# Reordered step schedule of the hypergraph layer, with the mid-layer split and the residual work divided into separate steps

A Trainium2 kernel in raw Bass, reviewed for correctness before it was run.

## The reference

~~~python
import numpy as np
import jax
import jax.numpy as jnp
def _softmax(x, axis=-1):
    return jax.nn.softmax(x, axis=axis)
def _gelu(x):
    return jax.nn.gelu(x, approximate=True)
def _silu(x):
    return jax.nn.silu(x)
def _sigmoid(x):
    return jax.nn.sigmoid(x)
def _layernorm(x, axis=-1, eps=1e-5):
    m = jnp.mean(x, axis=axis, keepdims=True)
    v = jnp.var(x, axis=axis, keepdims=True)
    return (x - m) / jnp.sqrt(v + eps)
def _scatter_add(tgt, idx, src, axis=0):
    return tgt.at[idx].add(src)
def _segment_sum(src, seg, n):
    return jax.ops.segment_sum(src, seg, n)
kernel_name = 'mk_adj_preln_d4_adj_512_411138'
def setup_inputs(seed: int = 0):
    np.random.seed(seed)
    _w = jnp.asarray
    def _rec_inputs():
        import jax
        import jax.numpy as jnp
        _gk = jax.random.key(seed)
        x = 7.22e-05 + 1 * jax.random.normal(jax.random.fold_in(_gk, 1), (128, 64, 512), jnp.float32)
        _w = (1.0 + jnp.arange(64, dtype=jnp.float32)) ** -0.5
        _w = _w / _w.mean()
        _pij = jnp.clip(0.0625 * _w[:, None] * _w[None, :], 0.0, 1.0)
        _a = jax.random.uniform(jax.random.fold_in(_gk, 2), (128, 64, 64)) < _pij
        _a = jnp.logical_or(_a, jnp.swapaxes(_a, -1, -2))
        _a = jnp.logical_or(_a, jnp.eye(64, dtype=bool))
        _af = _a.astype(jnp.float32)
        _af = _af * jax.random.uniform(jax.random.fold_in(_gk, 3), (128, 64, 64), jnp.float32, 0.05, 1)
        adj = _af
        return x, adj
    x, adj = _rec_inputs()
    def _L0_gnn_setup():
        import jax, jax.numpy as jnp
        import numpy as np
        EPS_LN = 1e-05
        def hypergraph_conv(x, adj, W, b):
            N, C, _ = adj.shape
            H = (adj != 0).astype(x.dtype)
            w = adj.reshape(N, -1)[:, :C]
            xw = jnp.einsum('ncd,hd->nch', x, W)
            Dn = jnp.einsum('nce,ne->nc', H, w)
            Dn = jnp.where(Dn > 0, 1.0 / Dn, 0.0)
            Be = H.sum(axis=1)
            Be = jnp.where(Be > 0, 1.0 / Be, 0.0)
            m = Be[:, :, None] * jnp.einsum('nce,nch->neh', H, xw)
            out = Dn[:, :, None] * jnp.einsum('nce,neh->nch', H, m)
            return out + b
        def layer_norm(x, g, b):
            mu = jnp.mean(x, axis=-1, keepdims=True)
            var = jnp.var(x, axis=-1, keepdims=True)
            return (x - mu) * jax.lax.rsqrt(var + EPS_LN) * g + b
        key = jax.random.key(seed)
        ks = jax.random.split(key, 4)
        N, C, Din, Dh, Dout = (16, 1024, 512, 1024, 512)
        x = jax.random.normal(ks[0], (N, C, Din), dtype=jnp.float32)
        adj = jax.random.uniform(ks[1], (N, C, C), dtype=jnp.float32, minval=0.1, maxval=1.0)
        W1 = jax.random.normal(ks[2], (Dh, Din), dtype=jnp.float32) * (1.0 / np.sqrt(Din))
        b1 = jnp.zeros((Dh,), dtype=jnp.float32)
        gamma = jnp.ones((Dh,), dtype=jnp.float32)
        beta = jnp.zeros((Dh,), dtype=jnp.float32)
        W2 = jax.random.normal(ks[3], (Dout, Dh), dtype=jnp.float32) * (1.0 / np.sqrt(Dh))
        b2 = jnp.zeros((Dout,), dtype=jnp.float32)
        return {'x': x, 'adj': adj, 'W1': W1, 'b1': b1, 'gamma': gamma, 'beta': beta, 'W2': W2, 'b2': b2}
    _L0_gnn_all = _L0_gnn_setup()
    _L0_gnn_in = {k: v for k, v in _L0_gnn_all.items() if k in ('W1', 'b1', 'gamma', 'beta', 'W2', 'b2', )}
    del _L0_gnn_all
    def _L1_gnn_setup():
        import jax, jax.numpy as jnp
        import numpy as np
        B, N, F_IN, F_HID, F_OUT = (32, 1024, 512, 512, 512)
        def _gcn_layer(x, adj, W, b):
            support = jnp.einsum('bnf,fh->bnh', x, W)
            return jnp.einsum('bnm,bmh->bnh', adj, support) + b
        key = jax.random.key(seed)
        ks = jax.random.split(key, 8)
        def xavier(k, fan_in, fan_out):
            bound = float(np.sqrt(6.0 / (fan_in + fan_out)))
            return jax.random.uniform(k, (fan_in, fan_out), jnp.float32, -bound, bound)
        return {'batch_graph': jax.random.normal(ks[0], (B, N, F_IN), jnp.float32), 'adj': jax.random.uniform(ks[1], (B, N, N), jnp.float32), 'W1': xavier(ks[2], F_IN, F_HID), 'b1': jnp.zeros((F_HID,), jnp.float32), 'W2': xavier(ks[3], F_HID, F_HID), 'b2': jnp.zeros((F_HID,), jnp.float32), 'W3': xavier(ks[4], F_HID, F_OUT), 'b3': jnp.zeros((F_OUT,), jnp.float32)}
    _L1_gnn_all = _L1_gnn_setup()
    _L1_gnn_in = {k: v for k, v in _L1_gnn_all.items() if k in ('W1', 'b1', 'W2', 'b2', 'W3', 'b3', )}
    del _L1_gnn_all
    def _L2_gnn_setup():
        import jax, jax.numpy as jnp
        import numpy as np
        B, N, DIN, DOUT, K = (4, 2048, 512, 512, 3)
        key = jax.random.key(seed)
        ks = jax.random.split(key, 8)
        X = jax.random.normal(ks[0], (B, N, DIN), dtype=jnp.float32)
        A = jax.random.uniform(ks[1], (B, N, N), dtype=jnp.float32)
        Wv = jax.random.normal(ks[2], (DIN, DOUT), dtype=jnp.float32) * 0.02
        bv = jax.random.normal(ks[3], (DOUT,), dtype=jnp.float32) * 0.02
        aw = jax.random.normal(ks[4], (2 * DOUT, 1), dtype=jnp.float32) * 0.05
        ab = jax.random.normal(ks[5], (1,), dtype=jnp.float32) * 0.05
        Wk = jax.random.normal(ks[6], (K, DIN, DOUT), dtype=jnp.float32) * 0.02
        bk = jax.random.normal(ks[7], (K, DOUT), dtype=jnp.float32) * 0.02
        return {'X': X, 'A': A, 'Wv': Wv, 'bv': bv, 'aw': aw, 'ab': ab, 'Wk': Wk, 'bk': bk}
    _L2_gnn_all = _L2_gnn_setup()
    _L2_gnn_in = {k: v for k, v in _L2_gnn_all.items() if k in ('Wv', 'bv', 'aw', 'ab', 'Wk', 'bk', )}
    del _L2_gnn_all
    def _L3_gnn_setup():
        import jax, jax.numpy as jnp
        import numpy as np
        EPS = 1e-06
        key = jax.random.key(seed)
        k1, k2, k3 = jax.random.split(key, 3)
        B, N, F, O = (8, 4096, 512, 512)
        x = jax.random.normal(k1, (B, N, F), dtype=jnp.float32)
        adj = jax.random.uniform(k2, (B, N, N), dtype=jnp.float32)
        W = jax.random.normal(k3, (O, 2 * F), dtype=jnp.float32) * (1.0 / np.sqrt(2 * F))
        return {'x': x, 'adj': adj, 'W': W}
    _L3_gnn_all = _L3_gnn_setup()
    _L3_gnn_in = {k: v for k, v in _L3_gnn_all.items() if k in ('W', )}
    del _L3_gnn_all
    return {
        "x": x,
        "adj": adj,
        "L0_gnn_W1": _L0_gnn_in["W1"],
        "L0_gnn_b1": _L0_gnn_in["b1"],
        "L0_gnn_gamma": _L0_gnn_in["gamma"],
        "L0_gnn_beta": _L0_gnn_in["beta"],
        "L0_gnn_W2": _L0_gnn_in["W2"],
        "L0_gnn_b2": _L0_gnn_in["b2"],
        "L1_gnn_W1": _L1_gnn_in["W1"],
        "L1_gnn_b1": _L1_gnn_in["b1"],
        "L1_gnn_W2": _L1_gnn_in["W2"],
        "L1_gnn_b2": _L1_gnn_in["b2"],
        "L1_gnn_W3": _L1_gnn_in["W3"],
        "L1_gnn_b3": _L1_gnn_in["b3"],
        "L2_gnn_Wv": _L2_gnn_in["Wv"],
        "L2_gnn_bv": _L2_gnn_in["bv"],
        "L2_gnn_aw": _L2_gnn_in["aw"],
        "L2_gnn_ab": _L2_gnn_in["ab"],
        "L2_gnn_Wk": _L2_gnn_in["Wk"],
        "L2_gnn_bk": _L2_gnn_in["bk"],
        "L3_gnn_W": _L3_gnn_in["W"],
    }
def reference(x, adj, L0_gnn_W1, L0_gnn_b1, L0_gnn_gamma, L0_gnn_beta, L0_gnn_W2, L0_gnn_b2, L1_gnn_W1, L1_gnn_b1, L1_gnn_W2, L1_gnn_b2, L1_gnn_W3, L1_gnn_b3, L2_gnn_Wv, L2_gnn_bv, L2_gnn_aw, L2_gnn_ab, L2_gnn_Wk, L2_gnn_bk, L3_gnn_W):
    import jax
    import jax.numpy as jnp
    def _L0_gnn_ref(x, adj, W1, b1, gamma, beta, W2, b2):
        import jax, jax.numpy as jnp
        import numpy as np
        EPS_LN = 1e-05
        def hypergraph_conv(x, adj, W, b):
            N, C, _ = adj.shape
            H = (adj != 0).astype(x.dtype)
            w = adj.reshape(N, -1)[:, :C]
            xw = jnp.einsum('ncd,hd->nch', x, W)
            Dn = jnp.einsum('nce,ne->nc', H, w)
            Dn = jnp.where(Dn > 0, 1.0 / Dn, 0.0)
            Be = H.sum(axis=1)
            Be = jnp.where(Be > 0, 1.0 / Be, 0.0)
            m = Be[:, :, None] * jnp.einsum('nce,nch->neh', H, xw)
            out = Dn[:, :, None] * jnp.einsum('nce,neh->nch', H, m)
            return out + b
        def layer_norm(x, g, b):
            mu = jnp.mean(x, axis=-1, keepdims=True)
            var = jnp.var(x, axis=-1, keepdims=True)
            return (x - mu) * jax.lax.rsqrt(var + EPS_LN) * g + b
        h = jax.nn.relu(hypergraph_conv(x, adj, W1, b1))
        h = layer_norm(h, gamma, beta)
        y = hypergraph_conv(h, adj, W2, b2)
        return y + x
    def _L1_gnn_ref(batch_graph, adj, W1, b1, W2, b2, W3, b3):
        import jax, jax.numpy as jnp
        import numpy as np
        B, N, F_IN, F_HID, F_OUT = (32, 1024, 512, 512, 512)
        def _gcn_layer(x, adj, W, b):
            support = jnp.einsum('bnf,fh->bnh', x, W)
            return jnp.einsum('bnm,bmh->bnh', adj, support) + b
        x = jax.nn.relu(_gcn_layer(batch_graph, adj, W1, b1))
        x = jax.nn.relu(_gcn_layer(x, adj, W2, b2))
        out = _gcn_layer(x, adj, W3, b3)
        return out
    def _L2_gnn_ref(X, A, Wv, bv, aw, ab, Wk, bk):
        import jax, jax.numpy as jnp
        import numpy as np
        B, N, DIN, DOUT, K = (4, 2048, 512, 512, 3)
        d = Wv.shape[1]
        Xw = X @ Wv + bv
        sj = Xw @ aw[:d, 0]
        si = Xw @ aw[d:, 0]
        e = jax.nn.leaky_relu(sj[:, None, :] + si[:, :, None] + ab[0], negative_slope=0.2)
        alpha_matrix = A * jnp.exp(e)
        transition = alpha_matrix / (jnp.sum(alpha_matrix, axis=-1, keepdims=True) + 1e-12)
        H = jnp.zeros(X.shape[:-1] + (d,), dtype=X.dtype)
        Xk = X
        for k in range(Wk.shape[0]):
            H = H + Xk @ Wk[k] + bk[k]
            Xk = jnp.einsum('bij,bjd->bid', transition, Xk)
        return jax.nn.relu(H)
    def _L3_gnn_ref(x, adj, W):
        import jax, jax.numpy as jnp
        import numpy as np
        EPS = 1e-06
        deg = jnp.sum(adj, axis=-1, keepdims=True)
        agg = jnp.einsum('bij,bjf->bif', adj, x) / jnp.maximum(deg, EPS)
        cat = jnp.concatenate([x, agg], axis=2)
        out = jnp.einsum('bnf,of->bno', cat, W)
        return jax.nn.relu(out)
    h = jnp.maximum(_layernorm(x, axis=-1), 0.0)
    x = x + _L0_gnn_ref(h, adj, L0_gnn_W1, L0_gnn_b1, L0_gnn_gamma, L0_gnn_beta, L0_gnn_W2, L0_gnn_b2)
    h = jnp.maximum(_layernorm(x, axis=-1), 0.0)
    x = x + _L1_gnn_ref(h, adj, L1_gnn_W1, L1_gnn_b1, L1_gnn_W2, L1_gnn_b2, L1_gnn_W3, L1_gnn_b3)
    h = jnp.maximum(_layernorm(x, axis=-1), 0.0)
    x = x + _L2_gnn_ref(h, adj, L2_gnn_Wv, L2_gnn_bv, L2_gnn_aw, L2_gnn_ab, L2_gnn_Wk, L2_gnn_bk)
    h = jnp.maximum(_layernorm(x, axis=-1), 0.0)
    x = x + _L3_gnn_ref(h, adj, L3_gnn_W)
    return x
_drawn_inputs = setup_inputs
def setup_inputs(seed=0):
    import zlib
    import numpy as np
    out = dict(_drawn_inputs(seed))
    spreads = {'L0_gnn_b1': (0.0, 0.1),
     'L0_gnn_gamma': (1.0, 0.2),
     'L0_gnn_beta': (0.0, 0.1),
     'L0_gnn_b2': (0.0, 0.284),
     'L1_gnn_b1': (0.0, 0.336),
     'L1_gnn_b2': (0.0, 0.8),
     'L1_gnn_b3': (0.0, 2.0)}
    factors = {'L2_gnn_Wv': 8.0,
     'L2_gnn_bv': 64.0,
     'L2_gnn_aw': 8.0,
     'L2_gnn_Wk': 8.0,
     'L2_gnn_bk': 64.0,
     'L3_gnn_W': 8.0}
    for name, (base, spread) in spreads.items():
        noise = np.random.default_rng([zlib.crc32(name.encode()), seed]).standard_normal(out[name].shape)
        drawn = base * np.exp(spread * noise) if base else spread * noise
        out[name] = jnp.asarray(drawn.astype(out[name].dtype))
    for name, factor in factors.items():
        out[name] = (out[name] * factor).astype(out[name].dtype)
    return out
~~~

## The kernel before

This version passed the check below.

Parts that the change does not touch are left out, as marked.

~~~python
from contextlib import ExitStack
import numpy as np
import concourse.bass as bass
from concourse import mybir
P = 128
SLOTS = 4
F32 = mybir.dt.float32
F32R = mybir.dt.float32r
ALU = mybir.AluOpType
ACT = mybir.ActivationFunctionType
AX_X = mybir.AxisListType.X
EPS_LN = 1e-5
EPS_ALPHA = 1e-12
EPS_DEG = 1e-6
LEAK = 0.2
def order_hyper():
    return [
        ("lin1", 0), ("adj0", 3), ("lin1", 1), ("mid", 0), ("resid", 0), ("lin1", 2), ("mid", 1), ("resid", 1),
        ("lin1", 3), ("mid", 2), ("resid", 2), ("mid", 3), ("resid", 3),
        ("adja", 0), ("adja", 1), ("lina", 0), ("adjb", 0), ("stats_n", 0), ("hprep_n", 0), ("lina", 1), ("adjb", 1),
        ("hprep_n", 1), ("norm_n", 0), ("hprep_n", 2), ("split_n", 0), ("hprep_n", 3), ("linb", 0), ("hyp_n", 0),
        ("adja", 2), ("stats_n", 1), ("norm_n", 1), ("split_n", 1), ("linb", 1), ("hyp_n", 1),
        ("adja", 3), ("lina", 2), ("adjb", 2), ("stats_n", 2), ("norm_n", 2), ("split_n", 2),
        ("lina", 3), ("adjb", 3), ("stats_n", 3), ("linb", 2), ("hyp_n", 2), ("norm_n", 3), ("split_n", 3),
        ("adj0_n", 0), ("linb", 3), ("hyp_n", 3), ("adj0_n", 1), ("adj0_n", 2),
    ]
def order_gcn():
    steps = []
    for c in range(3):
        for t in range(SLOTS):
            if c == 2 and t < 3:
                steps += [("asplit_n", t), ("split_n", t)]
            steps.append((f"lin{c}", t))
            if t == 0:
                steps.append((f"adj{c}", 3))
            else:
                steps.append((f"adj{c + 1}", t - 1) if c < 2 else ("adj0_n", t - 1))
            if c == 0:
                steps.append(("resid", t))
            if c == 1:
                steps += [("stats_n", t)] + ([("norm_n", t - 1)] if t else [])
            if c == 2 and t == 0:
                steps.append(("norm_n", 3))
            if c == 2 and t == 3:
                steps += [("asplit_n", 3), ("split_n", 3)]
    return steps
def order_diffuse():
    return [
        ("lin2", 0), ("tr", 3), ("sj", 0), ("lin2", 1), ("sj", 1), ("tt", 0), ("lin2", 2), ("sj", 2), ("tt", 1),
        ("lin2", 3), ("sj", 3), ("tt", 2), ("lin1", 0), ("resid", 0), ("tt", 3), ("adj1", 0), ("lin1", 1),
        ("adj1", 1), ("resid", 1), ("lin1", 2), ("adj1", 2), ("stats_n", 0), ("resid", 2),
        ("lin1", 3), ("adj1", 3), ("norm_n", 0), ("stats_n", 1), ("resid", 3),
        ("lin0", 0), ("adj0", 0), ("norm_n", 1), ("stats_n", 2), ("lin0", 1), ("adj0", 1), ("tr_n", 0),
        ("norm_n", 2), ("stats_n", 3), ("lin0", 2), ("adj0", 2), ("tr_n", 1), ("norm_n", 3),
        ("lin0", 3), ("adj0", 3), ("tr_n", 2),
    ]
def order_mean():
    return [
        ("wb", 0), ("tr", 3), ("asplit", 0), ("wb", 1), ("asplit", 1), ("resid", 0), ("wb", 2), ("asplit", 2),
        ("resid", 1), ("wb", 3), ("asplit", 3), ("resid", 2), ("resid", 3),
        ("wa", 0), ("stats_n", 0), ("ag", 0), ("norm_n", 0), ("wa", 1), ("stats_n", 1), ("ag", 1), ("norm_n", 1),
        ("tr_n", 0), ("wa", 2), ("stats_n", 2), ("ag", 2), ("norm_n", 2), ("tr_n", 1), ("wa", 3), ("stats_n", 3),
        ("ag", 3), ("norm_n", 3), ("tr_n", 2),
    ]
ORDERS = [order_hyper(), order_gcn(), order_diffuse(), order_mean()]
RENAMED = [{"hprep_n": None, "hyp_n": None}, {"asplit_n": None, "split_n": None, "adj0_n": "tr_n"}, {},
           {"stats_n": None, "norm_n": None, "tr_n": None}]
LAST = [[(ren.get(name, name), t) for name, t in order if ren.get(name, name)] for order, ren in zip(ORDERS, RENAMED)]
LAST[0] = [step for name, t in LAST[0] for step in ([("asplit_n", t)] if name == "split_n" else []) + [(name, t)]]
SPLIT_AFTER = [
    [("lin1", 1), ("lin1", 2), ("lin1", 3), ("adja", 0), ("adja", 1), ("adjb", 0), ("adjb", 1), ("adja", 2),
     ("adja", 3), ("adjb", 2), ("adjb", 3), ("linb", 2)],
    [(f"lin{c}", t) for c in range(3) for t in range(SLOTS)],
    [(f"lin{c}", t) for c in (2, 1) for t in range(SLOTS)],
    [],
]
PLACE = [[0, 1, 2, 3], [4, 5, 0], [3, 2, 1], [4, 5]]
RAW = 4
def graph_stack(nc, x, adj, adj_t, w0a, w0b, gamma_c, b0a, beta_c, b0b, w1, b1, wv_t, bv_c, aw_c, ab, wk, bk, w3_t, out):
    rows, F = x.shape
    N = adj.shape[1]
    HID = w0a.shape[1]
    TILES = rows // P
    GROUPS = TILES // SLOTS
    KB = F // P
    assert 2 * N == P and HID == 2 * F and F == 512 and TILES % SLOTS == 0
    with ExitStack() as ctx:
        def sb(name, shape, dt=F32):
            return ctx.enter_context(nc.sbuf_tensor(name, shape, dt))
        def sem(name):
            return ctx.enter_context(nc.semaphore(name))
# ... lines 92 to 140 left out
        D_SUM, D_POS, D_ZERO, D_SAFE, D_INV, D_OUT, M_SUM, DM_SUM = range(8)
        score = sb("score", [P, 6, SLOTS])
        S_J, S_I, S_IB, S_SUM, S_EPS, S_INV = range(6)
        ps = ctx.enter_context(nc.psum_tensor("ps", [P, SLOTS, 2, F], F32))
# ... lines 145 to 152 left out
        raw_loaded = [sem(f"raw_loaded{i}") for i in range(RAW)]
        s = sems("", "adj_loaded rows_loaded stats moments var_eps rstd norm relu resid split_hi split_lo "
                     "final raw_hi raw_lo raw_scaled cols_loaded vec_loaded b1_loaded pool_const ready spread "
                     "spread_used vec_const vec_out bk_loaded bk_sum")
        s0 = sems("l0_", "inc w_sum w_hi w_lo size_max size_inv size_hi size_lo binc hyp m_hi m_lo d_sum d_pos d_zero d_safe "
                         "d_inv d_out dm_sum adj0 adj0_hi adj0_lo lin1 affine relu2 stats2 moments2 var_eps2 rstd2 "
                         "norm2 rowa_hi rowa_lo adja adja_hi adja_lo rowb_hi rowb_lo adjb adjb_hi adjb_lo linb "
                         "res_b res_beta")
        s1 = sems("l1_", "asplit_hi asplit_lo " + " ".join(
            f"adj{c} adj{c}_hi adj{c}_lo lin{c} bias{c} row{c}_hi row{c}_lo" for c in range(3)))
        s2 = sems("l2_", "s_j s_i s_ib diag tr tr_hi tr_lo lin2 row2_hi row2_lo sj score leak exp alpha s_eps s_inv trans "
                         "tt tt_hi tt_lo adj1 row1_hi row1_lo adj0 biased")
        s3 = sems("l3_", "asplit_hi asplit_lo deg deg_max deg_inv tr tr_hi tr_lo wb row_hi row_lo wa ag scaled summed")
        def n(g, t):
# ... lines 167 to 175 left out
        FULL = GROUPS - 1
# ... lines 177 to 210 left out
        def _(sp):
            def load_x(layer, g, t):
                if layer > 0 or not first(g):
                    sp.wait_ge(s["resid"], nl(layer, g, t) - SLOTS)
                if layer > 0:
                    sp.wait_ge(x_stored[t], 16 * ((layer - 1) * GROUPS + 1) + 16 * g)
# ... lines 217 to 273 left out
        def _(pe):
# ... lines 275 to 297 left out
            def hyper(g, name, t, i):
                if name == "hyp":
# ... lines 300 to 304 left out
                    nc.tensor.matmul(ps[:, t, 0, P:P + 2], inc_t[:, t, :], w_r[:, t, :], start=True, stop=True
                                     ).then_inc(s0["hyp"], 1)
                if name == "adj0":
                    pe.wait_ge(s0["d_sum"], i)
                    pe.wait_ge(s["split_lo"], nl(0, g, t))
                    mix_transposed(t).then_inc(s0["adj0"], 1)
                if name == "lin1":
                    pe.wait_ge(s0["adj0_lo"], i)
                    if first(g):
# ... lines 314 to 316 left out
                    linear(0, t, PLACE[0][0])
                    linear(1, t, PLACE[0][1]).then_inc(s0["lin1"], 1)
                if name == "adja":
                    pe.wait_ge(s0["rowa_lo"], i)
                    mix_transposed(t).then_inc(s0["adja"], 1)
                if name == "lina":
                    pe.wait_ge(s0["adja_lo"], i)
                    linear(1, t, PLACE[0][2], stop=False)
                if name == "adjb":
                    pe.wait_ge(s0["rowb_lo"], i)
                    mix_transposed(t).then_inc(s0["adjb"], 1)
                if name == "linb":
                    pe.wait_ge(s0["adjb_lo"], i)
                    linear(1, t, PLACE[0][3], start=False).then_inc(s0["linb"], 1)
            def gcn(g, name, t, i):
                c = int(name[3])
                if name == "adj0":
                    pe.wait_ge(s["split_lo"], nl(1, g, t))
                    pe.wait_ge(s1["asplit_lo"], i)
                    if first(g):
                        pe.wait_ge(s0["adjb_lo"], n(FULL, t))
                elif name in ("adj1", "adj2"):
                    pe.wait_ge(s1[f"row{c - 1}_lo"], i)
# ... lines 340 to 348 left out
            def diffuse(g, name, t, i):
                if name == "tr":
                    pe.wait_ge(s["norm"], nl(2, g, t))
                    if first(g):
                        pe.wait_ge(s1["adj2_lo"], n(FULL, t))
                    transposes(t).then_inc(s2["tr"], 1)
                if name == "lin2":
# ... lines 356 to 364 left out
                if name == "tt":
                    pe.wait_ge(s2["trans"], i)
                    nc.tensor.transpose(ps[:, t, 0, 0:P], edge(t), ident[:]).then_inc(s2["tt"], 1)
                if name == "lin1":
                    pe.wait_ge(s2["tt_lo"], i)
                    linear(0, t, PLACE[2][1], stop=False)
# ... lines 371 to 373 left out
                if name == "lin0":
                    linear(1, t, PLACE[2][0], stop=False)
                if name == "adj0":
                    pe.wait_ge(s2["row1_lo"], i)
                    mix(1, t, start=False).then_inc(s2["adj0"], 1)
            def mean(g, name, t, i):
                if name == "tr":
# ... lines 381 to 396 left out
            WORK = [(hyper, ("hyp", "adj0", "lin1", "adja", "lina", "adjb", "linb")),
                    (gcn, ("adj0", "adj1", "adj2", "lin0", "lin1", "lin2")),
                    (diffuse, ("tr", "lin2", "sj", "tt", "lin1", "adj1", "lin0", "adj0")),
                    (mean, ("tr", "wb", "wa", "ag"))]
            def body(layer, g, order):
                for name, t in order:
                    L, G = target(layer, g, name)
# ... lines 404 to 416 left out
            for t in range(SLOTS - 1):
                hyper(0, "adj0", t, n(0, t))
            pe.wait_ge(s["vec_out"], 1)
            for j in range(2 * KB):
# ... lines 421 to 429 left out
        def _(act):
            def relu(out_ap, in_ap):
                return nc.scalar.activation(out_ap, in_ap, ACT.Relu)
            def copy(out_ap, in_ap):
                return nc.scalar.activation(out_ap, in_ap, ACT.Copy)
            def split_weights(b):
                place, k, _ = split_blocks[b]
                if BETA0 <= b < block_end[0]:
                    act.wait_ge(s["raw_scaled"], b - BETA0 + 1)
                else:
                    wait_block(act, KB + b)
                copy(w_hi[:, place, k, :], raw[:, (KB + b) % RAW, :]).then_inc(s["raw_hi"], 1)
            def split(layer, g, t):
                act.wait_ge(s["norm"], nl(layer, g, t))
                relu(normed[:, t, :], normed[:, t, :]).then_inc(s["relu"], 1)
                act.wait_ge(s["relu"], nl(layer, g, t))
                if layer == 0 and not first(g):
                    act.wait_ge(s0["adjb"], n(g, t) - SLOTS)
                elif layer == 1 and first(g):
                    act.wait_ge(s0["adjb"], n(FULL, t))
                elif layer == 1:
                    act.wait_ge(s1["adj2"], n(g, t) - SLOTS)
                copy(row_hi[:, t, :], normed[:, t, :]).then_inc(s["split_hi"], 1)
            def hyper(g, name, t, i):
                if name == "split":
                    split(0, g, t)
                if name == "hyp":
                    act.wait_ge(s0["hyp"], i)
                    if not first(g):
                        act.wait_ge(s0["dm_sum"], g)
                    nc.scalar.activation(adj_hi[:, t, :], ps[:, t, 0, 0:P], ACT.Copy,
                                         accum_out=deg[:, M_SUM, t:t + 1]).then_inc(s0["m_hi"], 1)
                if name in ("adj0", "adja", "adjb"):
                    act.wait_ge(s0[name], i)
                    copy(col_hi[:, t, :], ps[:, t, 0, :]).then_inc(s0[name + "_hi"], 1)
                if name == "lin1":
                    act.wait_ge(s0["affine"], i)
                    relu(wide[:, t, :], wide[:, t, :]).then_inc(s0["relu2"], 1)
                if name == "mid":
                    act.wait_ge(s0["norm2"], i)
                    copy(row_hi[:, t, :], wide[:, t, 0:F]).then_inc(s0["rowa_hi"], 1)
                if name == "adja":
                    copy(row_hi[:, t, :], wide[:, t, F:HID]).then_inc(s0["rowb_hi"], 1)
            def gcn(g, name, t, i):
                if name == "split":
                    split(1, g, t)
                if name == "asplit":
                    act.wait_ge(s["adj_loaded"], 32 * (GROUPS + 1) + 32 * g)
                    if first(g):
                        act.wait_ge(s0["adjb"], n(FULL, t))
                    else:
                        act.wait_ge(s1["adj2"], i - SLOTS)
                    copy(adj_hi[:, t, :], adj_in[:, t, :]).then_inc(s1["asplit_hi"], 1)
                if name in ("adj0", "adj1", "adj2"):
                    act.wait_ge(s1[name], i)
                    copy(col_hi[:, t, :], ps[:, t, 0, :]).then_inc(s1[name + "_hi"], 1)
                if name in ("lin0", "lin1"):
                    c = int(name[3])
                    act.wait_ge(s1[f"bias{c}"], i)
                    relu(row_hi[:, t, :], wide[:, t, 0:F]).then_inc(s1[f"row{c}_hi"], 1)
            def diffuse(g, name, t, i):
                if name == "tr":
                    act.wait_ge(s2["tr"], i)
                    relu(col_hi[:, t, :], ps[:, t, 0, :]).then_inc(s2["tr_hi"], 1)
                if name == "lin2":
                    act.wait_ge(s2["lin2"], i)
                    copy(row_hi[:, t, :], ps[:, t, 1, :]).then_inc(s2["row2_hi"], 1)
                if name == "sj":
                    act.wait_ge(s2["leak"], i)
                    nc.scalar.activation(edge(t), edge(t), ACT.Exp).then_inc(s2["exp"], 1)
                if name == "tt":
                    act.wait_ge(s2["tt"], i)
                    copy(adj_hi[:, t, :], ps[:, t, 0, 0:P]).then_inc(s2["tt_hi"], 1)
                if name == "adj1":
                    act.wait_ge(s2["adj1"], i)
                    copy(row_hi[:, t, :], ps[:, t, 0, :]).then_inc(s2["row1_hi"], 1)
            def mean(g, name, t, i):
# ... lines 507 to 512 left out
                if name == "asplit":
                    act.wait_ge(s["adj_loaded"], 32 * (3 * GROUPS + 1) + 32 * g)
                    if first(g):
                        act.wait_ge(s2["adj0"], n(FULL, t))
                    else:
                        act.wait_ge(s3["ag"], i - SLOTS)
                    copy(adj_hi[:, t, :], adj_in[:, t, :]).then_inc(s3["asplit_hi"], 1)
            WORK = [hyper, gcn, diffuse, mean]
            def body(layer, g, order):
                last = isinstance(g, int) and g == GROUPS - 1 and layer < 3
                b = block_end[layer]
                if last:
                    if layer == 1:
                        act.wait_ge(s0["linb"], TILES)
                    if layer == 2:
                        act.wait_ge(s1["lin1"], TILES)
                    start_block(act, KB + b)
                for name, t in order:
                    L, G = target(layer, g, name)
                    WORK[L](G, name.removesuffix("_n"), t, n(G, t))
                    if last and layer == 0 and (name, t) == ("mid", 3):
                        for c in range(2):
                            act.dma_start(b0a_bc[:, c, :], b1[c].to_broadcast([P, F])).then_inc(s["b1_loaded"], 16)
                    if last and (name, t) in SPLIT_AFTER[layer]:
                        if b + 1 < block_end[layer + 1]:
                            start_block(act, KB + b + 1)
                        split_weights(b)
                        b += 1
            for t in range(SLOTS):
                hyper(0, "split", t, n(0, t))
                hyper(0, "hyp", t, n(0, t))
            for t in range(SLOTS - 1):
                hyper(0, "adj0", t, n(0, t))
            for b in range(block_end[0]):
                split_weights(b)
            for layer in range(4):
                groups(act, layer, body)
        @block.vector
        def _(dve):
            V = nc.vector
            def lo_of(out_ap, full, hi):
                return V.tensor_tensor(out_ap, full, f32(hi), ALU.subtract)
            def carry_wait():
                V.memset(consts[:, 3:4], 0.0)
            def statistics(layer, g, t):
                dve.wait_ge(x_loaded[t], 16 * (layer * GROUPS + 1) + 16 * g)
                V.bn_stats(stats[:, t, 0:6], x_in[:, t, :]).then_inc(s["stats"], 1)
                dve.wait_ge(s["stats"], nl(layer, g, t))
                carry_wait()
                V.bn_aggr(moments[:, t, :], stats[:, t, 0:6]).then_inc(s["moments"], 1)
            def normalise(layer, g, t):
                dve.wait_ge(s["rstd"], nl(layer, g, t))
                i = n(g, t)
                if layer == 0 and not first(g):
                    dve.wait_ge(s0["res_b"], i - SLOTS)
                if layer == 1 and first(g):
                    dve.wait_ge(s0["res_b"], n(FULL, t))
                if layer == 1 and not first(g) or layer == 2 and first(g):
                    dve.wait_ge(s["split_lo"], nl(layer, g, t) - SLOTS)
                if layer == 2 and not first(g):
                    dve.wait_ge(s2["tr"], i - SLOTS)
                if layer == 3:
                    dve.wait_ge(s2["tr"] if first(g) else s3["tr"], n(FULL, t) if first(g) else i - SLOTS)
                V.tensor_scalar(normed[:, t, :], x_in[:, t, :], moments[:, t, 0:1], rstd[:, t:t + 1],
                                ALU.subtract, ALU.mult).then_inc(s["norm"], 1)
            def hyper(g, name, t, i):
                if name == "stats":
                    statistics(0, g, t)
                if name == "norm":
                    normalise(0, g, t)
                if name == "hprep":
                    if t == 0:
                        dve.wait_ge(s["adj_loaded"], 32 * (g + 1))
                        if not first(g):
                            dve.wait_ge(s0["hyp"], g * SLOTS)
                    V.tensor_scalar(inc_t[:, t, :], adj_in[:, t, :], 0.0, 0.0, ALU.not_equal, ALU.add,
                                    accum_out=size[:, 0, t:t + 1]).then_inc(s0["inc"], 1)
                if name == "hprep" and t == SLOTS - 1:
                    V.tensor_tensor(w_sum[:], adj_in[:, :, 0], adj_in[:, :, N], ALU.add).then_inc(s0["w_sum"], 1)
                    dve.wait_ge(s0["inc"], i)
                    V.tensor_scalar_max(size[:, 1, :], size[:, 0, :], 1.0).then_inc(s0["size_max"], 1)
                    dve.wait_ge(s0["w_sum"], g + 1)
                    V.tensor_copy(w_r[:, :, 0], w_sum[:]).then_inc(s0["w_hi"], 1)
                    dve.wait_ge(s0["size_max"], g + 1)
                    V.reciprocal(size[:, 2, :], size[:, 1, :]).then_inc(s0["size_inv"], 1)
                    dve.wait_ge(s0["w_hi"], g + 1)
                    lo_of(w_r[:, :, 1], w_sum[:], w_r[:, :, 0]).then_inc(s0["w_lo"], 1)
                    dve.wait_ge(s0["size_inv"], g + 1)
                    V.tensor_copy(size_r[:, 0, :], size[:, 2, :]).then_inc(s0["size_hi"], 1)
                    dve.wait_ge(s0["size_hi"], g + 1)
                    lo_of(size_r[:, 1, :], size[:, 2, :], size_r[:, 0, :]).then_inc(s0["size_lo"], 1)
                    dve.wait_ge(s0["size_lo"], g + 1)
                    for u in range(SLOTS):
                        V.tensor_scalar(binc_hi[:, u, :], f32(inc_t[:, u, :]), f32(size_r[:, 0, u:u + 1]), None, ALU.mult)
# ... lines 607 to 612 left out
                if name == "hyp" and t == SLOTS - 1:
                    dve.wait_ge(s0["d_sum"], i)
                    V.tensor_scalar(deg[:, D_POS, :], deg[:, D_SUM, :], 0.0, None, ALU.is_gt).then_inc(s0["d_pos"], 1)
                    dve.wait_ge(s0["d_pos"], g + 1)
                    V.tensor_scalar(deg[:, D_ZERO, :], deg[:, D_POS, :], -1.0, 1.0, ALU.mult, ALU.add
                                    ).then_inc(s0["d_zero"], 1)
                    dve.wait_ge(s0["d_zero"], g + 1)
                    V.scalar_tensor_tensor(deg[:, D_SAFE, :], deg[:, D_SUM, :], 0.0, deg[:, D_ZERO, :],
                                           ALU.max, ALU.add).then_inc(s0["d_safe"], 1)
                    dve.wait_ge(s0["d_safe"], g + 1)
                    V.reciprocal(deg[:, D_INV, :], deg[:, D_SAFE, :]).then_inc(s0["d_inv"], 1)
                    dve.wait_ge(s0["d_inv"], g + 1)
                    V.tensor_tensor(deg[:, D_OUT, :], deg[:, D_INV, :], deg[:, D_POS, :], ALU.mult
                                    ).then_inc(s0["d_out"], 1)
                    dve.wait_ge(s0["d_out"], g + 1)
                    V.tensor_tensor(deg[:, DM_SUM, :], deg[:, D_OUT, :], deg[:, M_SUM, :], ALU.mult
                                    ).then_inc(s0["dm_sum"], 1)
                if name in ("adj0", "adja", "adjb"):
                    dve.wait_ge(s0[name + "_hi"], i)
                    lo_of(col_lo[:, t, :], ps[:, t, 0, :], col_hi[:, t, :]).then_inc(s0[name + "_lo"], 1)
                if name == "lin1":
                    dve.wait_ge(s0["lin1"], i)
                    if first(g):
                        dve.wait_ge(s["vec_loaded"], 64)
                    else:
                        dve.wait_ge(s0["rowb_lo"], i - SLOTS)
                    V.scalar_tensor_tensor(wide[:, t, :], ps[:, t, :, :].rearrange("p a f -> p (a f)"),
                                           deg[:, D_OUT, t:t + 1], b0a_bc[:].rearrange("p a f -> p (a f)"),
                                           ALU.mult, ALU.add).then_inc(s0["affine"], 1)
                if name == "mid":
                    dve.wait_ge(s0["relu2"], i)
                    for h in range(2):
                        V.bn_stats(stats2[:, t, 6 * h:6 * h + 6], wide[:, t, h * F:(h + 1) * F]).then_inc(s0["stats2"], 1)
                    dve.wait_ge(s0["stats2"], 2 * i)
                    carry_wait()
                    V.bn_aggr(moments2[:, t, :], stats2[:, t, :]).then_inc(s0["moments2"], 1)
                    dve.wait_ge(s0["rstd2"], i)
                    V.tensor_scalar(wide[:, t, :], wide[:, t, :], moments2[:, t, 0:1], rstd2[:, t:t + 1],
                                    ALU.subtract, ALU.mult).then_inc(s0["norm2"], 1)
                if name == "resid":
                    dve.wait_ge(s0["res_b"], i)
                    V.scalar_tensor_tensor(x_res[:, t, :], beta_bc[:], deg[:, DM_SUM, t:t + 1], x_res[:, t, :],
                                           ALU.mult, ALU.add).then_inc(s0["res_beta"], 1)
                if name == "linb":
                    dve.wait_ge(s0["linb"], i)
                    dve.wait_ge(s0["res_beta"], i)
                    V.scalar_tensor_tensor(x_res[:, t, :], ps[:, t, 1, :], deg[:, D_OUT, t:t + 1], x_res[:, t, :],
                                           ALU.mult, ALU.add).then_inc(s["final"], 1)
            def gcn(g, name, t, i):
                if name == "stats":
                    statistics(1, g, t)
                if name == "norm":
                    normalise(1, g, t)
                if name in ("adj0", "adj1", "adj2"):
                    dve.wait_ge(s1[name + "_hi"], i)
                    lo_of(col_lo[:, t, :], ps[:, t, 0, :], col_hi[:, t, :]).then_inc(s1[name + "_lo"], 1)
                if name in ("lin0", "lin1"):
                    c = int(name[3])
                    dve.wait_ge(s1[name], i)
                    if c == 0 and first(g):
                        dve.wait_ge(s["b1_loaded"], 32)
                        dve.wait_ge(s0["rowb_lo"], n(FULL, t))
                    V.tensor_tensor(wide[:, t, 0:F], ps[:, t, 1, :], b0a_bc[:, c, :], ALU.add).then_inc(s1[f"bias{c}"], 1)
                    dve.wait_ge(s1[f"row{c}_hi"], i)
                    V.scalar_tensor_tensor(row_lo[:, t, :], wide[:, t, 0:F], 0.0, f32(row_hi[:, t, :]),
                                           ALU.max, ALU.subtract).then_inc(s1[f"row{c}_lo"], 1)
                if name == "lin2":
                    dve.wait_ge(s1[name], i)
                    dve.wait_ge(s["resid"], nl(1, g, t))
                    V.tensor_tensor(x_res[:, t, :], ps[:, t, 1, :], x_res[:, t, :], ALU.add).then_inc(s["final"], 1)
            def diffuse(g, name, t, i):
                if name == "stats":
                    statistics(2, g, t)
                if name == "norm":
                    normalise(2, g, t)
                    dve.wait_ge(s["norm"], nl(2, g, t))
                    for v, at, done in ((vj_bc, S_J, "s_j"), (vi_bc, S_I, "s_i")):
# ... lines 690 to 728 left out
                if name == "adj1":
                    dve.wait_ge(s2["row1_hi"], i)
                    lo_of(row_lo[:, t, :], ps[:, t, 0, :], row_hi[:, t, :]).then_inc(s2["row1_lo"], 1)
                if name == "adj0":
                    dve.wait_ge(s2["adj0"], i)
                    V.tensor_tensor(wide[:, t, 0:F], ps[:, t, 1, :], bk_bc[:], ALU.add).then_inc(s2["biased"], 1)
                    dve.wait_ge(s2["biased"], i)
                    dve.wait_ge(s["resid"], nl(2, g, t))
                    V.scalar_tensor_tensor(x_res[:, t, :], wide[:, t, 0:F], 0.0, x_res[:, t, :], ALU.max, ALU.add
                                           ).then_inc(s["final"], 1)
            def mean(g, name, t, i):
# ... lines 740 to 759 left out
                if name == "ag":
# ... lines 761 to 766 left out
                    dve.wait_ge(s3["summed"], i)
                    dve.wait_ge(s["resid"], nl(3, g, t))
                    V.scalar_tensor_tensor(x_res[:, t, :], wide[:, t, 0:F], 0.0, x_res[:, t, :], ALU.max, ALU.add
                                           ).then_inc(s["final"], 1)
            WORK = [hyper, gcn, diffuse, mean]
            def body(layer, g, order):
                for name, t in order:
                    L, G = target(layer, g, name)
# ... lines 775 to 796 left out
            for t in range(SLOTS - 1):
                hyper(0, "adj0", t, n(0, t))
            for j in range(2):
                V.tensor_scalar(spread[:, j, :], ones[:], beta_col[:, j:j + 1], None, ALU.mult).then_inc(s["spread"], 1)
# ... lines 801 to 808 left out
            V.tensor_copy(beta_bc[:], ps[:, 3, 1, :]).then_inc(s["vec_out"], 1)
            for layer in range(4):
                groups(dve, layer, body)
        @block.gpsimd
        def _(pool):
            Q = nc.gpsimd
            def lo_of(out_ap, full, hi):
                return Q.tensor_tensor(out_ap, full, f32(hi), ALU.subtract)
            def split_weights(b):
                place, k, _ = split_blocks[b]
                pool.wait_ge(s["raw_hi"], b + 1)
                lo_of(w_lo[:, place, k, :], raw[:, (KB + b) % RAW, :], w_hi[:, place, k, :]).then_inc(s["raw_lo"], 1)
            def reciprocal_deviation(layer, g, t):
                pool.wait_ge(s["moments"], nl(layer, g, t))
                if layer > 0 or not first(g):
                    pool.wait_ge(s["norm"], nl(layer, g, t) - SLOTS)
                Q.tensor_tensor(var_eps[:, t:t + 1], moments[:, t, 1:2], eps_ln[:], ALU.add
                                ).then_inc(s["var_eps"], 1)
                pool.wait_ge(s["var_eps"], nl(layer, g, t))
                Q.tensor_tensor(rstd[:, t:t + 1], var_eps[:, t:t + 1], half_neg, ALU.pow).then_inc(s["rstd"], 1)
            def split(layer, g, t):
                pool.wait_ge(s["split_hi"], nl(layer, g, t))
                lo_of(row_lo[:, t, :], normed[:, t, :], row_hi[:, t, :]).then_inc(s["split_lo"], 1)
            def stored(layer, g, t):
                if layer > 0 or not first(g):
                    pool.wait_ge(x_stored[t], 16 * layer * GROUPS + 16 * g)
            def hyper(g, name, t, i):
                if name == "stats":
                    reciprocal_deviation(0, g, t)
                if name == "split":
                    split(0, g, t)
                if name == "mid":
                    pool.wait_ge(s0["moments2"], i)
                    Q.tensor_tensor(var_eps2[:, t:t + 1], moments2[:, t, 1:2], eps_ln[:], ALU.add
                                    ).then_inc(s0["var_eps2"], 1)
                    pool.wait_ge(s0["var_eps2"], i)
                    Q.tensor_tensor(rstd2[:, t:t + 1], var_eps2[:, t:t + 1], half_neg, ALU.pow).then_inc(s0["rstd2"], 1)
                    pool.wait_ge(s0["rowa_hi"], i)
                    lo_of(row_lo[:, t, :], wide[:, t, 0:F], row_hi[:, t, :]).then_inc(s0["rowa_lo"], 1)
                if name == "resid":
                    stored(0, g, t)
                    if first(g) and t == 0:
                        pool.wait_ge(s["vec_loaded"], 64)
                    pool.wait_ge(s["relu"], i)
                    Q.tensor_tensor(x_res[:, t, :], x_in[:, t, :], normed[:, t, :], ALU.add).then_inc(s["resid"], 1)
                    pool.wait_ge(s["resid"], i)
                    Q.tensor_tensor(x_res[:, t, :], x_res[:, t, :], b0b_bc[:], ALU.add).then_inc(s0["res_b"], 1)
                if name == "adja":
                    pool.wait_ge(s0["rowb_hi"], i)
                    lo_of(row_lo[:, t, :], wide[:, t, F:HID], row_hi[:, t, :]).then_inc(s0["rowb_lo"], 1)
            def gcn(g, name, t, i):
                if name == "stats":
                    reciprocal_deviation(1, g, t)
                if name == "split":
                    split(1, g, t)
                if name == "asplit":
                    pool.wait_ge(s1["asplit_hi"], i)
                    lo_of(adj_lo[:, t, :], adj_in[:, t, :], adj_hi[:, t, :]).then_inc(s1["asplit_lo"], 1)
                if name == "resid":
                    stored(1, g, t)
                    pool.wait_ge(s["norm"], nl(1, g, t))
                    Q.tensor_tensor(x_res[:, t, :], x_in[:, t, :], b1_bc[:], ALU.add).then_inc(s["resid"], 1)
            def diffuse(g, name, t, i):
                if name == "stats":
                    reciprocal_deviation(2, g, t)
                if name == "resid":
                    stored(2, g, t)
                    pool.wait_ge(s["norm"], nl(2, g, t))
                    Q.tensor_tensor(x_res[:, t, :], x_in[:, t, :], ones[:, 0:1].to_broadcast([P, F]), ALU.mult).then_inc(s["resid"], 1)
            def mean(g, name, t, i):
                if name == "stats":
                    reciprocal_deviation(3, g, t)
                if name == "resid":
                    stored(3, g, t)
                    pool.wait_ge(s["norm"], nl(3, g, t))
                    Q.tensor_tensor(x_res[:, t, :], x_in[:, t, :], ones[:, 0:1].to_broadcast([P, F]), ALU.mult).then_inc(s["resid"], 1)
                if name == "asplit":
                    pool.wait_ge(s3["asplit_hi"], i)
                    lo_of(adj_lo[:, t, :], adj_in[:, t, :], adj_hi[:, t, :]).then_inc(s3["asplit_lo"], 1)
            WORK = [hyper, gcn, diffuse, mean]
            def body(layer, g, order):
                last = isinstance(g, int) and g == GROUPS - 1 and layer < 3
                b = block_end[layer]
                for name, t in order:
                    L, G = target(layer, g, name)
# ... lines 894 to 921 left out
def kernel(x, adj, L0_gnn_W1, L0_gnn_b1, L0_gnn_gamma, L0_gnn_beta, L0_gnn_W2, L0_gnn_b2, L1_gnn_W1, L1_gnn_b1,
# ... lines 923 to 946 left out
    ins = {k: nc.dram_tensor(k, v.shape, mybir.dt.from_np(v.dtype), kind="ExternalInput").ap() for k, v in arrays.items()}
    out = nc.dram_tensor("out", arrays["x"].shape, F32, kind="ExternalOutput").ap()
# ... lines 949 to 954 left out
~~~

## The change

The change re-interleaves the hypergraph layer's step list so that the second aggregation starts earlier and independent work fills each engine's waits. The hidden-layer normalisation (`mid`) is separated from its high/low split (`midsplit`). The GpSimd residual preparation (`resid`) is separated from the VectorE beta correction (`residb`). The next group's normalisation is released by the residual add that reads `normed`, rather than by the later bias add.

~~~diff
--- before.py
+++ after.py
@@ -14,16 +14,16 @@
 EPS_DEG = 1e-6
 LEAK = 0.2
 def order_hyper():
     return [
-        ("lin1", 0), ("adj0", 3), ("lin1", 1), ("mid", 0), ("resid", 0), ("lin1", 2), ("mid", 1), ("resid", 1),
-        ("lin1", 3), ("mid", 2), ("resid", 2), ("mid", 3), ("resid", 3),
-        ("adja", 0), ("adja", 1), ("lina", 0), ("adjb", 0), ("stats_n", 0), ("hprep_n", 0), ("lina", 1), ("adjb", 1),
-        ("hprep_n", 1), ("norm_n", 0), ("hprep_n", 2), ("split_n", 0), ("hprep_n", 3), ("linb", 0), ("hyp_n", 0),
-        ("adja", 2), ("stats_n", 1), ("norm_n", 1), ("split_n", 1), ("linb", 1), ("hyp_n", 1),
-        ("adja", 3), ("lina", 2), ("adjb", 2), ("stats_n", 2), ("norm_n", 2), ("split_n", 2),
-        ("lina", 3), ("adjb", 3), ("stats_n", 3), ("linb", 2), ("hyp_n", 2), ("norm_n", 3), ("split_n", 3),
-        ("adj0_n", 0), ("linb", 3), ("hyp_n", 3), ("adj0_n", 1), ("adj0_n", 2),
+        ("lin1", 0), ("adj0", 3), ("lin1", 1), ("mid", 0), ("midsplit", 0), ("lin1", 2), ("mid", 1), ("midsplit", 1),
+        ("lin1", 3), ("adja", 0), ("mid", 2), ("adja", 1), ("midsplit", 2), ("mid", 3), ("lina", 0), ("adjb", 0),
+        ("midsplit", 3), ("resid", 0), ("lina", 1), ("adjb", 1), ("resid", 1), ("adja", 2), ("residb", 0), ("linb", 0),
+        ("resid", 2), ("adja", 3), ("hprep_n", 0), ("hprep_n", 1), ("hprep_n", 2), ("hprep_n", 3), ("resid", 3),
+        ("residb", 1), ("linb", 1), ("stats_n", 0), ("hyp_n", 0), ("hyp_n", 1), ("stats_n", 1), ("lina", 2), ("adjb", 2),
+        ("norm_n", 0), ("split_n", 0), ("norm_n", 1), ("split_n", 1), ("lina", 3), ("residb", 2), ("stats_n", 2),
+        ("adjb", 3), ("adj0_n", 0), ("residb", 3), ("linb", 2), ("hyp_n", 2), ("norm_n", 2), ("split_n", 2),
+        ("stats_n", 3), ("adj0_n", 1), ("linb", 3), ("hyp_n", 3), ("norm_n", 3), ("split_n", 3), ("adj0_n", 2),
     ]
 def order_gcn():
     steps = []
     for c in range(3):
@@ -464,9 +464,9 @@
                     copy(col_hi[:, t, :], ps[:, t, 0, :]).then_inc(s0[name + "_hi"], 1)
                 if name == "lin1":
                     act.wait_ge(s0["affine"], i)
                     relu(wide[:, t, :], wide[:, t, :]).then_inc(s0["relu2"], 1)
-                if name == "mid":
+                if name == "midsplit":
                     act.wait_ge(s0["norm2"], i)
                     copy(row_hi[:, t, :], wide[:, t, 0:F]).then_inc(s0["rowa_hi"], 1)
                 if name == "adja":
                     copy(row_hi[:, t, :], wide[:, t, F:HID]).then_inc(s0["rowb_hi"], 1)
@@ -563,11 +563,11 @@
             def normalise(layer, g, t):
                 dve.wait_ge(s["rstd"], nl(layer, g, t))
                 i = n(g, t)
                 if layer == 0 and not first(g):
-                    dve.wait_ge(s0["res_b"], i - SLOTS)
+                    dve.wait_ge(s["resid"], i - SLOTS)
                 if layer == 1 and first(g):
-                    dve.wait_ge(s0["res_b"], n(FULL, t))
+                    dve.wait_ge(s["resid"], n(FULL, t))
                 if layer == 1 and not first(g) or layer == 2 and first(g):
                     dve.wait_ge(s["split_lo"], nl(layer, g, t) - SLOTS)
                 if layer == 2 and not first(g):
                     dve.wait_ge(s2["tr"], i - SLOTS)
@@ -648,9 +648,9 @@
                     V.bn_aggr(moments2[:, t, :], stats2[:, t, :]).then_inc(s0["moments2"], 1)
                     dve.wait_ge(s0["rstd2"], i)
                     V.tensor_scalar(wide[:, t, :], wide[:, t, :], moments2[:, t, 0:1], rstd2[:, t:t + 1],
                                     ALU.subtract, ALU.mult).then_inc(s0["norm2"], 1)
-                if name == "resid":
+                if name == "residb":
                     dve.wait_ge(s0["res_b"], i)
                     V.scalar_tensor_tensor(x_res[:, t, :], beta_bc[:], deg[:, DM_SUM, t:t + 1], x_res[:, t, :],
                                            ALU.mult, ALU.add).then_inc(s0["res_beta"], 1)
                 if name == "linb":
@@ -842,8 +842,9 @@
                     Q.tensor_tensor(var_eps2[:, t:t + 1], moments2[:, t, 1:2], eps_ln[:], ALU.add
                                     ).then_inc(s0["var_eps2"], 1)
                     pool.wait_ge(s0["var_eps2"], i)
                     Q.tensor_tensor(rstd2[:, t:t + 1], var_eps2[:, t:t + 1], half_neg, ALU.pow).then_inc(s0["rstd2"], 1)
+                if name == "midsplit":
                     pool.wait_ge(s0["rowa_hi"], i)
                     lo_of(row_lo[:, t, :], wide[:, t, 0:F], row_hi[:, t, :]).then_inc(s0["rowa_lo"], 1)
                 if name == "resid":
                     stored(0, g, t)
~~~

## The check

The check is the build for the chip, then a run in the instruction-level simulator with its race detector on. The run must end, and the outputs must be finite and agree with the reference within bounds. The ways it can end:

A. it passes
B. a data race: two accesses to the same memory (SBUF, PSUM or DRAM) that nothing orders, a PSUM bank conflict among them
C. a semaphore race: a wait that different increments can meet, or an increment or clear that is not ordered with a wait and can change what the wait sees
D. deadlock or hang: instructions wait on each other for ever, whether the build finds the cycle, the simulator stops, or the run times out
E. NaN or inf turns up in an output or on the way
F. wrong values: finite, but they differ from the reference by more than the check allows
G. a read of memory that was never written or still holds another tile's data, or an access out of bounds
H. the build refuses the kernel: no space, an operand or instruction that the hardware rules do not allow, or a check of the builder such as low-precision accumulation
I. the chip stops the program with an error

## The review, before the run

Every compute engine walks one shared list. A cycle therefore needs a wait on work that sits later in that list, or a SyncE order that conflicts with it. Positions below count the new `order_hyper` from 1.

**Moved waits on `normed`.** `normalise` now waits `s["resid"]` at `i - SLOTS`, or at `n(FULL, t)` when entering layer 1.
- That semaphore is raised by the GpSimd add that reads `x_in` and `normed`. The following `res_b` add reads only `x_res` and `b0b_bc`, so the weaker wait covers the last residual read.
- The other readers are ScalarE's in-place relu and its copy, and the GpSimd `split_lo`. VectorE's own `lin1` wait already covers them through `lin1` ← `adj0_lo` ← `adj0_hi` ← `adj0` ← `split_lo`.
- Layer 0 counts start at zero, so `n(g,t)` equals the `s["resid"]` value. Only GpSimd increments it, in tile order.

**Split steps, producer before consumer.**
- `mid` is at 4, 7, 11, 14; `midsplit` at 5, 8, 13, 17; `adja` at 10, 12, 22, 26. Each `rowa_hi` follows its `norm2`, and each `adja` follows its `rowa_lo`.
- `resid` is at 18, 21, 25, 31; `residb` at 23, 32, 45, 49; `linb` at 24, 33, 50, 56. Both `res_b` and `res_beta` are raised before their waits.
- `norm_n` is at 40, 42, 52, 58, after every `resid`.
- Each name still runs tiles 0 to 3 once per group, so monotone counts keep their meaning.

**PSUM, bank `ps[:, t, 0]`.**
- `adja` overwrites `lin1` output after `rowa_lo`, which implies `affine`.
- `adjb` follows `lina`, which waits `adja_lo`.
- `hyp_n` (35, 36, 51, 57) follows the same tile's `linb`, which waits `adjb_lo`.
- `adj0_n` (48, 55, 60) waits `d_sum` and follows `hyp_n` 0, 1, 2.

**PSUM, bank `ps[:, t, 1]`.** `lina` leaves an accumulation open until `linb`, and nothing else writes that bank in between. The next `lin1` waits `adj0_lo`, which VectorE issues after reading `linb`: 24<48, 33<55, 50<60, and tile 3 in the next group.

**SBUF reuse.**
- `row_hi` at `split_n` (41, 43, 53, 59) waits `adjb` (16, 20, 39, 47).
- `col_hi` at `adj0_n` follows `linb` on TensorE.
- `adj_hi` and `adj_lo` are replaced only after `adjb`, through `hyp` or the `asplit` wait.
- `wide` is guarded by `rowb_lo`.
- `DM_SUM` and `D_OUT` are rewritten at 57, after `residb` 3 (49) and `linb` 3 (56).
- `inc_t`, `binc` and `w_r` are guarded by the `hyp` wait at `hprep` tile 0.

**Last layer-0 group.** ScalarE no longer waits `norm2` at `mid`, yet it still issues the `b1` DMA there. The target `b0a_bc` was last read by `affine`; ScalarE passed that wait for tile 3 at step 9, before `mid` 3 at 14. The twelve `SPLIT_AFTER[0]` events keep their relative order, so blocks map as before. Assuming the unshown block list follows `PLACE[1]`, place 0 is rewritten from `adja` 3 onward, after the last `lin1`. `asplit_n` and `adj0_n` find `adjb` and `adjb_lo` already earlier.

**Deadlock, including SyncE.** The least trusted place is the unshown SyncE body.
- `load_x` waits `s["resid"]`, now raised at 18 to 31; `stats_n` is at 34, 37, 46, 54.
- If x loads precede the adjacency load, VectorE may stall at `hprep_n`. GpSimd still reaches `resid` 3, because none of its work up to there needs `hprep`, so no cycle closes.
- Load/store orders that the old list permitted still work: `linb` 0 and 1 precede all `stats_n`, and `linb` 2 (50) precedes `stats_n` 3 (54).
- `stored` needs only the previous group's stores.

**Names, shapes, numerics.** `midsplit` and `residb` lack the `_n` suffix and match by equality, so `split` and `resid` branches do not catch them. Arithmetic, operands and dtypes are unchanged, and no tile is read before its producer. The prologue is untouched.

Chances: A 0.90, B 0.03, C 0.01, D 0.04, E 0.002, F 0.01, G 0.003, H 0.004, I 0.001.

Forecast: A.

## The result

The version passed the check.

## Which parts matter

Each of these was run through the same check:

- the change without its part at lines 18 to 25 (from `("lin1", 0), ("adj0", 3), ("lin1", 1), ("mid", 0), ("resid", 0), ("lin`) of the kernel before: deadlocked ("DeadlockException: Deadlock detected! / simulate(): machine quiescent with 55 timeline(s) still parked — deadlock: /   core 0 I-119: parked on SemWait { wait: SyncWait { sync_type: semaphore, id: 123, ant_name: Some("final"), wait_mode: sem_ge_imm, wait_value: Some(1), wait_reg: None }, receive_overhead_ns: 0 }")
- the change without its part at lines 468 to 468 (from `if name == "mid":`) of the kernel before: passed the check
- the change without its part at lines 567 to 569 (from `dve.wait_ge(s0["res_b"], i - SLOTS)`) of the kernel before: passed the check

## Why

The list positions below count the new `order_hyper` from 1 to 60.

**The renamed branches need the new list; a run decides this.**
- With the old list kept and the rest of the change applied, the kernel deadlocked. In the old list `("adja", 0)` stands 14th, and `midsplit` and `residb` stand nowhere.
- TensorE's `adja` waits `pe.wait_ge(s0["rowa_lo"], i)`. `rowa_lo` is raised only under GpSimd's `if name == "midsplit":`, after `rowa_hi`, which ScalarE raises only under its own `midsplit`. Neither step would ever run.
- VectorE then waits at `adja` and never reaches its `linb`, which raises `final`. That step would also wait `res_beta`, which only `residb` raises.
- This fits the printed timeline, parked on `"final"` with `wait_value: Some(1)`. The engine of that waiter is not in the message.
- In the new list `midsplit` stands at 5, 8, 13 and 17, before `adja` at 10, 12, 22 and 26. `residb` stands at 23, 32, 45 and 49, before `linb` at 24, 33, 50 and 56.

**ScalarE's move to `midsplit` is not needed for correctness.**
- With that line left at `if name == "mid":`, the check still passed.
- The copy still waits `act.wait_ge(s0["norm2"], i)`, and GpSimd's `midsplit` still waits `rowa_hi`, now raised one or more steps earlier. The move changes the order of ScalarE's own work, not the copy's wait or operands.

**The weaker wait on `normed` is safe, and the stronger one would also have done.**
- GpSimd's residual step reads `normed` in one add, which raises `s["resid"]`. The next add reads `x_res` and `b0b_bc` and raises `res_b`, so `dve.wait_ge(s["resid"], i - SLOTS)` covers the last residual read.
- With the old `res_b` waits kept, the check passed too, because `res_b` comes from the same GpSimd step, at 18, 21, 25 and 31, before `norm_n` at 40, 42, 52 and 58.
- Dropping the wait altogether would still leave an indirect order (not run): GpSimd itself waits `s["resid"]` before its second add and raises the tile's next `rstd` in a later step, and `normalise` waits that `rstd`.

**PSUM.**
- `hyp_n` (35, 36, 51, 57) writes the first bank of a tile after that tile's `linb`, where TensorE waits `adjb_lo`, the last VectorE read of that bank.
- `adj0_n` (48, 55, 60) waits `d_sum`.
- `lina` opens an accumulation with `stop=False` in the second bank. `linb` continues it with `start=False`, and no step between them on the same tile writes that bank.

**Degree columns, a margin of one position.**
- VectorE rewrites `D_OUT` and `DM_SUM` at `hyp_n` of tile 3, position 57. Their last readers for the old group are `residb` 3 at 49 and `linb` 3 at 56.
- Swapping 56 and 57 would make VectorE scale tile 3 by the next group's degrees. Which fault the check would name is open (not run).

**Weight blocks.**
- `SPLIT_AFTER[0]` is unchanged and `b` advances by one per event. The twelve events stand at 3, 6, 9, 10, 12, 16, 20, 22, 26, 39, 47 and 50, in the same relative order as before, so each block still follows the same step.

**Not settled.**
- Most of the SyncE body, the `d_sum` code and the block list are left out above. The full pass covers them without isolating any one wait.
- The `residb` rename and the GpSimd `midsplit` line were not removed on their own.
- No timing is shown, so any gain in speed is open.

## On a chip

No chip run is shown. By the PSUM page, two engines that overlap on one bank and quadrant raise an error and can corrupt data, so a chip run would test whether the semaphores in the code keep them apart at real engine speeds. The speed of the new order is also open, as nothing shown measures it.

## The review in hindsight

The forecast was right. The step that decided it was numbering the list and placing every producer before its consumer: `midsplit` before `adja`, `residb` before `linb`, and `resid` before `norm_n`. The deadlock of the run without the new list shows that a list without the new names stalls; no run changed the order within the new list.

The argument that "the weaker wait covers the last residual read" also held in the full run. The run with the old waits kept adds that this relaxation could be left out with no effect on the result.

The review noted that the new names match by equality. It did not say outright that the renamed branches need the new list, nor that the ScalarE rename and the wait change are optional for correctness. It named the SyncE body as the least trusted place, and most of those lines are left out above, so its reasoning there was conditional and stayed untested in isolation.

## What to carry to other kernels

When a step in a shared schedule is divided into two named steps, check that every list that held the old step contains both names: a branch whose name never occurs raises no semaphore, and where nothing else raises that semaphore its waiters park for ever. Number the new order and check that each raise stands before the waits that need it, then do the same for buffers rewritten once per group, such as a degree column. When a wait is moved to an earlier semaphore, confirm that the increment sits on that engine's last read of the buffer or on a later compute instruction of that engine, and that the reads by every other engine are ordered by that wait or by another.
